# A change to a kernel

A Trainium2 kernel in raw Bass for eight cores. Each change is traced through the code before it is run; then its result is given, and at the end why.

## The inputs

From the reference program:

~~~python
kernel_name = 'mk_seq_preln_d1_jaxref_1024_d74f6b'
def setup_inputs(seed: int = 0):
    np.random.seed(seed)
    _w = jnp.asarray
    def _L0_attn_setup():
        import math
        import jax, jax.numpy as jnp
        import numpy as np
        HEADS = 16
        REL_WINDOW = 128
        key = jax.random.key(seed)
        k1, k2, k3, k4, k5 = jax.random.split(key, 5)
        b, s, d = (2, 2048, 1024)
        hd = d // HEADS
        R = 2 * REL_WINDOW + 1
        return {'x': jax.random.normal(k1, (b, s, d), dtype=jnp.float32), 'Wqkv': jax.random.normal(k2, (3 * d, d), dtype=jnp.float32) * (1.0 / math.sqrt(d)), 'bqkv': jax.random.normal(k3, (3 * d,), dtype=jnp.float32) * 0.02, 'Wr': jax.random.normal(k4, (R, hd), dtype=jnp.float32) * (1.0 / math.sqrt(hd)), 'br': jax.random.normal(k5, (R,), dtype=jnp.float32) * 0.02}
    _L0_attn_in = _L0_attn_setup()
    def _L0_ffn_setup():
        import jax, jax.numpy as jnp
        import numpy as np
        H_DIM, E_DIM = (1024, 512)
        N_SHARED, N_ROUTED, TOP_K = (2, 16, 4)
        B, S = (4, 2048)
        key = jax.random.key(seed)
        ks = jax.random.split(key, 6)
        sc = 1.0 / np.sqrt(H_DIM)
        ec = 1.0 / np.sqrt(E_DIM)
        return {'x': jax.random.normal(ks[0], (B, S, H_DIM), dtype=jnp.float32), 'shared_up': jax.random.uniform(ks[1], (N_SHARED, E_DIM, H_DIM), jnp.float32, -sc, sc), 'shared_down': jax.random.uniform(ks[2], (N_SHARED, H_DIM, E_DIM), jnp.float32, -ec, ec), 'routed_up': jax.random.uniform(ks[3], (N_ROUTED, E_DIM, H_DIM), jnp.float32, -sc, sc), 'routed_down': jax.random.uniform(ks[4], (N_ROUTED, H_DIM, E_DIM), jnp.float32, -ec, ec), 'router_w': jax.random.uniform(ks[5], (N_ROUTED, H_DIM), jnp.float32, -sc, sc)}
    _L0_ffn_in = _L0_ffn_setup()
    _d = {
        "L0_attn_x": _L0_attn_in["x"],
        "L0_attn_Wqkv": _L0_attn_in["Wqkv"],
        "L0_attn_bqkv": _L0_attn_in["bqkv"],
        "L0_attn_Wr": _L0_attn_in["Wr"],
        "L0_attn_br": _L0_attn_in["br"],
        "L0_ffn_shared_up": _L0_ffn_in["shared_up"],
        "L0_ffn_shared_down": _L0_ffn_in["shared_down"],
        "L0_ffn_routed_up": _L0_ffn_in["routed_up"],
        "L0_ffn_routed_down": _L0_ffn_in["routed_down"],
        "L0_ffn_router_w": _L0_ffn_in["router_w"],
    }
    _x0 = _d["L0_attn_x"]
    _d["L0_attn_x"] = jax.random.normal(jax.random.fold_in(jax.random.key(seed), 1), (4, 4096, 1024), dtype=_x0.dtype)
    del _x0
    return _d
~~~

## The kernel

This version passes the check below. Parts that the changes do not touch are left out, as marked.

~~~python
import contextlib
import numpy as np
import ml_dtypes
import concourse.bass as bass
import concourse.mybir as mybir
from concourse.bass_utils import run_bass_kernel_spmd
F32 = mybir.dt.float32
BF16 = mybir.dt.bfloat16
AF = mybir.ActivationFunctionType
ALU = mybir.AluOpType
AX = mybir.AxisListType
BF = ml_dtypes.bfloat16
H, HD, D, S, NQ = 16, 64, 1024, 4096, 2048
NKC, NQT, NE, ED = 32, 16, 18, 512
NG = 32
EPS = 1e-5
MSLACK = 24.0
VR, VL, VO, VB = 0, 1, 2, 3
def band_piece(kc, qt):
    p = (kc if kc != 31 else -1) - qt + 1
    return p if 0 <= p < 3 else None
BAND = (20, 22, 24, 26, 28, 30)
def kc_at(c):
    q4, i = 4 * (c // NKC % 4), c % NKC
    if i in BAND:
        return (q4 - 1 + BAND.index(i)) % NKC
    return (q4 + 5 + i - sum(b < i for b in BAND)) % NKC
def rp_step(g, j):
    return (2 if g == 0 else 22 if g == 1 else (g - 1) * NKC + 13) + 2 * j
def score_banks():
    qk, rp, had, k = {}, {}, [None] * 3, 0
    for c in range(NG * NKC):
        n = 3 if c < (NG - 1) * NKC else 2
        k = k % n
        qk[c] = (k, had[k])
        had[k] = ("exp", c)
        k += 1
        for g in (0, c // NKC + 1):
            for j in range(4):
                if g < NG and rp_step(g, j) == c:
                    k = k % n
                    rp[g, j] = (k, had[k])
                    had[k] = ("rp", g, j)
                    k += 1
    return qk, rp, had[2]
def up_at(th, e, i):
    if e < 2:
        return th * 144 + i // 4 * 8 + e * 4 + i % 4
    return th * 144 + e * 8 + i
def down_at(th, e, i):
    if e < 2:
        return th * 288 + i // 8 * 16 + e * 8 + i % 8
    return th * 288 + e * 16 + i
def q_spans(qblk, kc):
    out = []
    for j in range(4):
        qt = qblk * 4 + j
        if band_piece(kc, qt) is not None:
            v = VB
        elif kc >= 16:
            v = VO
        else:
            v = VR if kc > qt else VL
        if out and out[-1][2] == v:
            out[-1][1] = j + 1
        else:
            out.append([j, j + 1, v])
    return out
def build_program():
    nc = bass.Bass("TRN2", target_bir_lowering=False)
    es = contextlib.ExitStack()
    din = lambda n, s, dt=F32: nc.dram_tensor(n, s, dt, kind="ExternalInput")
# ... lines 73 to 84 left out
    out_d = nc.dram_tensor("out", [D, NQ], F32, kind="ExternalOutput")
    k_hbm = nc.dram_tensor("k_hbm", [8, 128, S], BF16)
    q_hbm = nc.dram_tensor("q_hbm", [8, 128, NQ], BF16)
    v_hbm = nc.dram_tensor("v_hbm", [NKC, 128, D], BF16)
    e_hbm = nc.dram_tensor("e_hbm", [2, 64, NQ], BF16)
    gate_hbm = nc.dram_tensor("gate_hbm", [2, 16, 1024], BF16)
    rp_hbm = nc.dram_tensor("rp_hbm", [2, 8, 128, 512], BF16)
    sbt = lambda n, s, dt: es.enter_context(nc.sbuf_tensor(n, s, dt))
    x_own = sbt("x_own", [128, 16384], F32)
    big1 = sbt("big1", [128, 24576], BF16)
    f32s = sbt("f32s", [128, 8192], F32)
# ... lines 96 to 113 left out
    wrt_sb = sbt("wrt_sb", [128, 128], BF16)
    rowbf = sbt("rowbf", [128, 2048], BF16)
    X_B = bass.AP(x_own, 0, [[16384, 128], [1, 16384]]).bitcast(BF16)
    B1_F = bass.AP(big1, 0, [[24576, 128], [1, 24576]]).bitcast(F32)
    F32S_B = bass.AP(f32s, 0, [[8192, 128], [1, 8192]]).bitcast(BF16)
    wq, wk, wv = [X_B[:, i * 8192:(i + 1) * 8192] for i in range(3)]
    xslab = [x_own[:, 12288:16384], B1_F[:, 4096:8192]]
    xlnsl = [big3[:, 0:4096], big3[:, 4096:8192], big1[:, 0:4096]]
    T1 = f32c[:, 0:1024]
# ... lines 123 to 128 left out
    vstage = [F32S_B[:, 6144 + i * 1024:7168 + i * 1024] for i in range(2)]
    xsq = [F32S_B[:, 8192 + i * 512:8704 + i * 512] for i in range(2)]
    ebf = F32S_B[0:64, 8192:12288]
    kaug = [[big1[:, (b * 2 + hh) * 4096:(b * 2 + hh + 1) * 4096] for hh in range(2)]
            for b in range(2)]
    qaug = [[big1[:, 16384 + (b * 2 + hh) * 2048:16384 + (b * 2 + hh + 1) * 2048]
             for hh in range(2)] for b in range(2)]
    vaug = [F32S_B[:, b * 6144:(b + 1) * 6144] for b in range(2)]
    rpsb = F32S_B[:, 12288:16384]
    pos = [big3[:, b * 3072:(b + 1) * 3072] for b in range(2)]
    pch = [bfc[:, i * 1024:(i + 1) * 1024] for i in range(4)]
    osb = [edgt[:, 0:512], edgt[:, 512:1024]]
    rec = edgt[:, 1024:1536]
    onm = edgt[:, 1536:2048]
    ptmp = f32c[:, 0:128]
    xln2 = [big1[:, 0:8192], big1[:, 8192:16384]]
    act = [big3[:, 0:4096], big3[:, 4096:8192]]
    wup = [F32S_B[:, 0:4096], F32S_B[:, 12288:16384]]
    wdn = [big1[:, 16384:20480], F32S_B[:, 6144:10240]]
    gateT = [big1[0:16, 20480:21504], big1[0:16, 21504:22528]]
    gbc = [bfc[:, 0:1024], bfc[:, 1024:2048]]
    route = bass.AP(bfc, 0, [[4096, 128], [1, 4096]]).bitcast(F32)[:, 1024:2048]
    W0, W1, W2, KEEP = [route[:, i * 128:(i + 1) * 128].rearrange("p (t e) -> p t e", t=8)
                        for i in range(4)]
    MX, SM = route[:, 512:520], route[:, 520:528]
# ... lines 154 to 156 left out
    BC2e = [f32c[:, 1536:2048] if blk == 1 else f32c[:, 3584:4096] for blk in range(4)]
    xsqe = [rowbf[:, i * 512:(i + 1) * 512] for i in range(4)]
    SP = [es.enter_context(nc.psum_tensor("SP0", [128, 1024], F32)),
          es.enter_context(nc.psum_tensor("SP1", [128, 1024], F32))]
    OA = es.enter_context(nc.psum_tensor("OA", [128, 512], F32))
    OB = es.enter_context(nc.psum_tensor("OB", [128, 512], F32))
    SP.append(es.enter_context(nc.psum_tensor("SP2", [128, 1024], F32)))
    PP = [SP[2][:, 0:512], SP[2][:, 512:1024]]
    qk_bank, rp_bank, st_had = score_banks()
    OO = [OA, OB]
    VP = SP[0]
    UP = [SP[0][:, 0:512], SP[0][:, 512:1024]]
    DN = [SP[1][:, 0:512], SP[1][:, 512:1024], OA[:, :], OB[:, :]]
    NRM = SP[1][0:64, 0:512]
    EDP = SP[1][0:64, 512:1024]
    def sems(names):
        return [es.enter_context(nc.semaphore(n)) for n in names.split()]
    d_const, d_w, d_wk, d_wq, d_wv, d_br, d_xo, d_e = sems(
        "d_const d_w d_wk d_wq d_wv d_br d_xo d_e")
    d_x = sems("d_x0 d_x1")
    d_vst = sems("d_vst0 d_vst1")
# ... lines 178 to 185 left out
    d_v = sems("d_v0 d_v1")
    d_va = sems("d_va0 d_va1 d_va2")
    d_q = sems("d_q0 d_q1")
    d_er = sems("d_er0 d_er1")
    d_pos = sems("d_pos0 d_pos1")
    d_rpw, t_rp, v_rp, v_patch = sems("d_rpw t_rp v_rp v_patch")
    t_qk, s_exp, t_pv, t_oa, v_oa, v_ob, v_epf = sems("t_qk s_exp t_pv t_oa v_oa v_ob v_epf")
    d_wrt, d_gst, d_out = sems("d_wrt d_gst d_out")
    d_gb = sems("d_gb0 d_gb1")
    d_wu = sems("d_wu0 d_wu1")
    d_wd = sems("d_wd0 d_wd1")
    v_c2, v_q2, s_c2, s_q2, t_s2, v_st2, v_var2, s_rs2, v_x2 = sems(
        "v_c2 v_q2 s_c2 s_q2 t_s2 v_st2 v_var2 s_rs2 v_x2")
    t_lg, v_lg, s_ex, v_g, t_gt, v_gt = sems("t_lg v_lg s_ex v_g t_gt v_gt")
    t_u, s_u, v_ac, t_d, v_d = sems("t_u s_u v_ac t_d v_d")
    pr_base = [16 * s if s < 4 else 64 + 8 * (s - 4) for s in range(9)]
    def sync_x(E, s_i):
        E.dma_start(out=xslab[s_i % 2].rearrange("p (c q) -> p c q", c=8),
                    in_=bass.AP(xT, s_i * 512, [[S, 128], [128 * S, 8], [1, 512]])
                    ).then_inc(d_x[s_i % 2], 16)
    def sync_q_rows(E, g):
        b, ch, q0 = g % 2, g // 4, (g % 4) * 512
        for hh in range(2):
            E.dma_start(out=qaug[b][hh][0:64, :].rearrange("p (v q) -> p v q", v=4),
                        in_=bass.AP(q_hbm, (ch * 128 + hh * 64) * NQ + q0,
                                    [[NQ, 64], [0, 4], [1, 512]])).then_inc(d_q[b], 16)
    def sync_e_store(E, blk):
        E.wait_ge(v_e, blk + 1)
        E.dma_start(out=bass.AP(e_hbm, blk * 512, [[NQ, 64], [64 * NQ, 2], [1, 512]]),
                    in_=ebf.rearrange("p (n q) -> p n q", n=2)[:, :, blk * 512:(blk + 1) * 512]
                    ).then_inc(d_e, 16)
    def sync_e_rows(E, g):
        b, ch, q0 = g % 2, g // 4, (g % 4) * 512
        E.wait_ge(d_e, 16 * min(g + 1, 4))
        for hh in range(2):
            E.dma_start(out=qaug[b][hh][64:66, :].rearrange("p (v q) -> p v q", v=4),
                        in_=bass.AP(e_hbm, (ch * 2 + hh) * NQ + q0,
                                    [[64 * NQ, 2], [16 * NQ, 4], [1, 512]])
                        ).then_inc(d_er[b], 16)
    def sync_pos(E, g):
        b = g % 2
        E.wait_ge(v_rp, 8 * (g + 1))
        E.dma_start(out=bass.AP(rp_hbm, b * 8 * 128 * 512,
                                [[512, 128], [128 * 512, 8], [1, 512]]),
                    in_=rpsb.rearrange("p (n r) -> p n r", n=8)).then_inc(d_rpw, 16)
        E.wait_ge(d_rpw, 16 * (g + 1))
        E.dma_start(out=pos[b].rearrange("p (n k) -> p n k", n=8),
                    in_=bass.AP(rp_hbm, b * 8 * 128 * 512 + 128,
                                [[511, 128], [128 * 512, 8], [1, 384]])
                    ).then_inc(d_pos[b], 16)
    def sync_x_own(E, c):
        if c:
            E.wait_ge(d_xo, 16 * c)
        E.dma_start(out=x_own[:, c * 2048:(c + 1) * 2048],
                    in_=xT.ap()[c * 128:(c + 1) * 128, 0:2048]).then_inc(d_xo, 16)
    def sync_gates(E, th):
        E.wait_ge(v_gt, 2 * (th + 1))
        E.dma_start(out=gate_hbm.ap()[th], in_=gateT[th]).then_inc(d_gst, 16)
        E.wait_ge(d_gst, 16 * (th + 1))
        for r_i in range(th * 16, th * 16 + 16):
            if r_i >= 2:
                E.wait_ge(v_ac, 8 * (r_i - 1))
            E.dma_start(out=gbc[r_i % 2], in_=bass.AP(gate_hbm, r_i * 1024, [[0, 128], [1, 1024]])
                        ).then_inc(d_gb[r_i % 2], 16)
    def sync_program(E):
        sync_x(E, 0)
        for dst, s in ((iden_bf[:, :], iden_i.ap()), (iota_sb[:, :], iota_i.ap()),
# ... lines 253 to 257 left out
                       (f32c[0:1, 3072:3584], brpad_i.ap())):
            E.dma_start(out=dst, in_=s).then_inc(d_const, 16)
        sync_x(E, 1)
        E.wait_ge(v_rows0, 1)
        E.dma_start(out=wraug[66:67, :], in_=rowbf[0:1, 1024:1536]).then_inc(d_br, 16)
        E.dma_start(out=wraug[67:68, :], in_=rowbf[0:1, 1536:2048]).then_inc(d_br, 16)
        E.wait_ge(v_xln, 1)
        sync_x(E, 2)
        for s_i in range(8):
# ... lines 267 to 276 left out
            for tc in range(4):
                kc = s_i * 4 + tc
                if s_i == 7 and tc == 2:
                    sync_e_store(E, 0)
                E.wait_ge(v_v, 2 * kc + 2)
                E.dma_start(out=v_hbm.ap()[kc], in_=vstage[kc % 2]).then_inc(d_vst[kc % 2], 16)
                if tc == 2 and s_i + 3 < 8:
                    E.wait_ge(v_xln, s_i + 2)
# ... lines 285 to 297 left out
        for i in range(4):
            E.wait_ge(d_kst[i], 16 * 24)
        for g in range(1, NG - 1):
            E.wait_ge(t_qk, NKC * g)
            sync_q_rows(E, g + 1)
            sync_e_rows(E, g + 1)
# ... lines 304 to 306 left out
        for th in range(2):
            if th == 0:
                sync_gates(E, 0)
            for i in range(16):
# ... lines 311 to 313 left out
                E.dma_start(out=out_d.ap()[c * 128:(c + 1) * 128, q0:q0 + 512],
                            in_=x_own[:, c * 2048 + q0:c * 2048 + q0 + 512]).then_inc(d_out, 16)
            if th == 0:
                sync_gates(E, 1)
        E.wait_ge(d_out, 16 * 32)
    def gpsimd_k_load(E, ch):
        for hh in range(2):
            E.dma_start(out=kaug[ch % 2][hh][0:64, :],
                        in_=k_hbm.ap()[ch, hh * 64:(hh + 1) * 64, :]).then_inc(d_k[ch % 2], 16)
    def gpsimd_v_load(E, ch, lo, hi, sem):
        va = vaug[ch % 2].rearrange("p (k c) -> p k c", c=192)
        for hh in range(2):
            E.dma_start(out=va[:, lo:hi, hh * 128:hh * 128 + 64],
                        in_=bass.AP(v_hbm, lo * 128 * D + ch * 128 + hh * 64,
                                    [[D, 128], [128 * D, hi - lo], [1, 64]])
                        ).then_inc(sem, 16)
    def gpsimd_program(E):
        E.dma_start(out=wraug[0:64, :], in_=wrpadT.ap()).then_inc(d_w, 16)
        E.dma_start(out=wedge[:, :].rearrange("p (f c) -> p f c", f=8),
                    in_=wedge_i.ap()).then_inc(d_w, 16)
        E.dma_start(out=wrt_sb[:, :].rearrange("p (c r) -> p c r", c=8),
                    in_=bass.AP(wrtT, 0, [[16, 128], [128 * 16, 8], [1, 16]])).then_inc(d_wrt, 16)
        for dst, src, sem in ((wk, wkT, d_wk), (wq, wqT, d_wq), (wv, wvT, d_wv)):
            for c in range(8):
                E.dma_start(out=dst[:, c * 1024:(c + 1) * 1024],
                            in_=src.ap()[c * 128:(c + 1) * 128, :]).then_inc(sem, 16)
        E.memset(big1[64:68, 16384:24576], 1.0)
# ... lines 341 to 344 left out
        E.wait_ge(d_vst[1], 16 * 8)
        gpsimd_v_load(E, 0, 0, 16, d_va[0])
        E.wait_ge(t_v, 48)
        E.memset(big1[64:66, 0:8192], 1.0)
# ... lines 349 to 353 left out
        E.wait_ge(d_vst[1], 16 * 14)
        gpsimd_v_load(E, 0, 16, 28, d_va[1])
        E.wait_ge(d_kst[0], 16 * 23)
        gpsimd_k_load(E, 0)
        E.wait_ge(d_vst[0], 16 * 16)
        E.wait_ge(d_vst[1], 16 * 16)
        gpsimd_v_load(E, 0, 28, 32, d_va[2])
        for i in range(4):
            E.wait_ge(d_kst[i], 16 * 24)
        E.wait_ge(d_e, 64)
        E.memset(vaug[1].rearrange("p (k c) -> p k c", c=192)[:, :, 64:128], 1.0)
        E.drain().then_inc(p_ones, 1)
        for ch in range(1, 8):
            if ch >= 2:
                E.wait_ge(t_pv, 4 * NKC * (ch - 1))
            gpsimd_k_load(E, ch)
            gpsimd_v_load(E, ch, 0, 32, d_v[ch % 2])
        for th in range(2):
            for e in range(NE):
                n = th * NE + e
                if n == 0:
                    E.wait_ge(t_pv, 28 * NKC)
                elif n == 1:
                    E.wait_ge(d_rpw, 16 * NG)
                    E.wait_ge(v_patch, 16)
                else:
                    E.wait_ge(t_u, up_at((n - 2) // NE, (n - 2) % NE, 7) + 1)
                E.dma_start(out=wup[e % 2].rearrange("p (c q) -> p c q", c=8),
                            in_=bass.AP(wupT, e * D * ED, [[ED, 128], [128 * ED, 8], [1, ED]])
                            ).then_inc(d_wu[e % 2], 16)
                if n == 0:
                    E.wait_ge(t_qk, 31 * NKC)
                elif n == 1:
                    E.wait_ge(t_pv, NG * NKC)
                else:
                    E.wait_ge(t_d, down_at((n - 2) // NE, (n - 2) % NE, 15) + 1)
                E.dma_start(out=wdn[e % 2].rearrange("p (c q) -> p c q", c=4),
                            in_=bass.AP(wdnT, e * D * ED, [[D, 128], [128 * D, 4], [1, D]])
                            ).then_inc(d_wd[e % 2], 16)
    def mm(E, dst, lhsT, rhs, start, stop):
        return E.matmul(dst, lhsT, rhs, start=start, stop=stop, skip_group_check=True)
    def tensor_norms(E, s_i, j):
        g = pr_base[s_i] + j
# ... lines 397 to 411 left out
    def tensor_stats(E, s_i, c):
        n = s_i * 8 + c
        if c == 0 and s_i:
            E.wait_ge(v_st, s_i)
        E.wait_ge(s_cast, n + 1)
        mm(E, OA[:, :], mean_bf[:, :], xlnsl[s_i % 3][:, c * 512:(c + 1) * 512], c == 0, c == 7)
        E.wait_ge(s_sq, n + 1)
        mm(E, OB[:, :], mean_bf[:, :], xsq[c % 2], c == 0, c == 7).then_inc(t_sq, 1)
    def tensor_bank(E, had):
        if had is not None and had[0] == "exp":
            E.wait_ge(s_exp, had[1] + 1)
        elif had is not None:
            E.wait_ge(v_rp, had[1] * 8 + had[2] * 2 + 2)
    def tensor_rp(E, g, jr):
        k, had = rp_bank[g, jr]
        tensor_bank(E, had)
        for r in (2 * jr, 2 * jr + 1):
            j = r % 4
            mm(E, SP[k][:, r % 2 * 512:r % 2 * 512 + 257],
               qaug[g % 2][r // 4][0:68, VB * 512 + j * 128:VB * 512 + (j + 1) * 128],
               wraug[0:68, 128:385], True, True).then_inc(t_rp, 1)
    def tensor_qk(E, c):
        g, kc = c // NKC, kc_at(c)
        b, qblk = g % 2, g % 4
        spans = q_spans(qblk, kc)
        k, had = qk_bank[c]
        tensor_bank(E, had)
        for hh in range(2):
            k_t = kaug[(g // 4) % 2][hh][0:66, kc * 128:(kc + 1) * 128]
            bank = SP[k][:, hh * 512:(hh + 1) * 512]
            for lo, hi, v in spans:
                r = mm(E, bank[:, lo * 128:hi * 128], k_t,
                       qaug[b][hh][0:66, v * 512 + lo * 128:v * 512 + hi * 128],
                       True, v != VB)
                if v == VB:
                    for j in range(lo, hi):
                        col = (hh * 4 + j) * 384 + band_piece(kc, qblk * 4 + j) * 128
                        r = mm(E, bank[:, j * 128:(j + 1) * 128], pos[b][:, col:col + 128],
                               iden_bf[:, :], False, j == hi - 1)
        r.then_inc(t_qk, 1)
    def tensor_pv(E, c):
        g, i, kc = c // NKC, c % NKC, kc_at(c)
        E.wait_ge(s_exp, c + 1)
        ch = g // 4
        va = vaug[ch % 2]
        if c < NKC and kc in (5, 16, 31):
            E.wait_ge(d_va[(5, 16, 31).index(kc)], 32)
        if c % (4 * NKC) == 0 and ch:
            E.wait_ge(d_v[ch % 2], 32 * ((ch + 1) // 2))
        for hh in range(2):
            if i == 0 and g:
                E.wait_ge(v_oa if hh == 0 else v_ob, g)
            r = mm(E, OO[hh][:, :], va[:, kc * 192 + hh * 64:kc * 192 + hh * 64 + 128],
                   pch[c % 4][:, hh * 512:(hh + 1) * 512], i == 0, i == NKC - 1)
            if hh == 0 and i == NKC - 1:
                r.then_inc(t_oa, 1)
        r.then_inc(t_pv, 1)
    def tensor_stats2(E, blk, c):
        n = blk * 8 + c
        E.wait_ge(v_c2 if blk < 2 else s_c2, n % 16 + 1)
        mm(E, PP[0], mean_bf[:, :],
           xln2[blk // 2][:, c * 1024 + blk % 2 * 512:c * 1024 + blk % 2 * 512 + 512],
           c == 0, c == 7)
        E.wait_ge(v_q2 if blk < 2 else s_q2, n % 16 + 1)
        mm(E, PP[1], mean_bf[:, :], xsqe[c % 4], c == 0, c == 7).then_inc(t_s2, 1)
    def tensor_logits(E, th):
        for tc in range(8):
            for dc in range(8):
                r = mm(E, PP[0][:, tc * 16:(tc + 1) * 16],
                       xln2[th][:, dc * 1024 + tc * 128:dc * 1024 + (tc + 1) * 128],
                       wrt_sb[:, dc * 16:(dc + 1) * 16], dc == 0, dc == 7)
        r.then_inc(t_lg, 1)
    def tensor_gates(E, th):
        E.wait_ge(v_g, th + 1)
        for tc in range(8):
            r = mm(E, PP[tc // 4][0:16, tc % 4 * 128:(tc % 4 + 1) * 128],
                   scb[:, tc * 16:(tc + 1) * 16], iden_bf[:, :], True, True)
        r.then_inc(t_gt, 1)
    def tensor_up(E, th, e, i):
        ec, jp = (i % 4, i // 4) if e < 2 else (i // 2, i % 2)
        n, u = th * NE + e, up_at(th, e, i)
        if i == 0:
            E.wait_ge(d_wu[e % 2], 16 * (n // 2 + 1))
        if u >= 2:
            E.wait_ge(s_u, u - 1)
        for dc in range(8):
            r = mm(E, UP[u % 2], wup[e % 2][:, dc * 512 + ec * 128:dc * 512 + (ec + 1) * 128],
                   xln2[th][:, dc * 1024 + jp * 512:dc * 1024 + (jp + 1) * 512],
                   dc == 0, dc == 7)
        r.then_inc(t_u, 1)
    def tensor_down(E, th, e, i):
# ... lines 503 to 510 left out
        if d == 2:
            E.wait_ge(v_oa, NG)
            E.wait_ge(v_ob, NG)
        if d >= 4:
            E.wait_ge(v_d, d - 3)
# ... lines 516 to 520 left out
    def tensor_program(E):
        E.wait_ge(v_rows0, 1)
        for jp in range(2):
            mm(E, VP[:, jp * 512:(jp + 1) * 512], ones_bf[0:1, :],
               rowbf[0:1, jp * 512:(jp + 1) * 512], True, True)
        mm(E, PP[0][0:64, :], ones_bf[0:1, 0:64], rowbf[0:1, 1024:1536], True, True)
        E.wait_ge(v_wr2, 1)
        mm(E, PP[1][0:64, :], ones_bf[0:64, 0:64], sqr[0][0:64, :],
# ... lines 529 to 532 left out
        for s_i in range(8):
# ... lines 534 to 575 left out
        E.wait_ge(s_pr, 96)
        E.wait_ge(v_nk, 8)
        E.wait_ge(d_br, 32)
        for c in range(NG * NKC):
            g, i, kc = c // NKC, c % NKC, kc_at(c)
            qblk, ch = g % 4, g // 4
            if i == 0:
                E.wait_ge(d_q[g % 2], 32 * (g // 2 + 1))
                E.wait_ge(d_er[g % 2], 32 * (g // 2 + 1))
                if qblk == 0:
                    E.wait_ge(p_ones, 2 if ch == 0 else 4)
                    E.wait_ge(d_k[ch % 2], 32 * (ch // 2 + 1))
            if i == BAND[0]:
                E.wait_ge(d_pos[g % 2], 16 * (g // 2 + 1))
            if qblk == 0 and kc == 31:
                E.wait_ge(v_patch, 2 * ch + 1)
            if qblk == 3 and kc == 16:
                E.wait_ge(v_patch, 2 * ch + 2)
            tensor_qk(E, c)
            for gr in (0, g + 1):
                for jr in range(4):
                    if gr < NG and c == rp_step(gr, jr):
                        if jr == 0:
                            E.wait_ge(d_q[gr % 2], 32 * (gr // 2 + 1))
                            E.wait_ge(d_er[gr % 2], 32 * (gr // 2 + 1))
                        tensor_rp(E, gr, jr)
            if g == NG - 1 and 2 <= i < 10:
                if i == 2:
                    tensor_bank(E, st_had)
                tensor_stats2(E, 0, i - 2)
            if g == NG - 1 and 17 <= i < 25:
                if i == 17:
                    E.wait_ge(v_st2, 1)
                tensor_stats2(E, 1, i - 17)
            if c >= 3 and not (g and i == 3):
                if g and i == 4:
                    tensor_pv(E, c - 4)
                tensor_pv(E, c - 3)
        for c in range(NG * NKC - 3, NG * NKC):
            tensor_pv(E, c)
        for th in range(2):
# ... lines 617 to 660 left out
        for i in range(16):
            tensor_down(E, 1, NE - 1, i)
    def vector_rp(E, g):
        for r in range(8):
            n = g * 8 + r
            E.wait_ge(t_rp, n + 1)
            if r == 0 and g:
                E.wait_ge(d_rpw, 16 * g)
            lg = SP[rp_bank[g, r // 2][0]][:, r % 2 * 512:r % 2 * 512 + 257]
            E.tensor_copy(rpsb[:, r * 512 + 128:r * 512 + 385], lg)
            E.tensor_copy(rpsb[:, r * 512:r * 512 + 128], lg[:, 0:1].to_broadcast([128, 128]))
            E.tensor_copy(rpsb[:, r * 512 + 385:(r + 1) * 512],
                          lg[:, 256:257].to_broadcast([128, 127]))
            E.drain().then_inc(v_rp, 1)
    def vector_patch(E, g):
        if g % 4 in (0, 3):
            j, p, ecol, col = (0, 0, 384, 0) if g % 4 == 0 else (3, 2, 128, 1)
            E.drain()
            for hh in range(2):
                E.tensor_copy(scal[:, 24 + hh:25 + hh],
                              rpsb[:, (hh * 4 + j) * 512 + ecol:(hh * 4 + j) * 512 + ecol + 1])
            E.drain()
            E.wait_ge(d_pos[g % 2], 16 * (g // 2 + 1))
            for hh in range(2):
                at = (hh * 4 + j) * 384 + p * 128
                E.tensor_scalar(ptmp, pos[g % 2][:, at:at + 128], scal[:, 24 + hh:25 + hh],
                                nbr[:, col:col + 1], ALU.subtract, ALU.mult)
                E.drain()
                E.tensor_scalar(pos[g % 2][:, at:at + 128], ptmp, scal[:, 24 + hh:25 + hh],
                                None, ALU.add)
                E.drain()
            E.drain().then_inc(v_patch, 1)
    def vector_ln(E, s_i, k):
        b = s_i % 2
        if k == 0:
            E.wait_ge(t_sq, (s_i + 1) * 8)
            E.tensor_copy(BC1, OA[:, :])
            E.drain()
            E.tensor_mul(BC2, BC1, BC1)
            E.drain()
        elif k == 1:
            E.tensor_sub(BC2, OB[:, :], BC2)
            E.drain().then_inc(v_st, 1)
            E.tensor_scalar(BC2, BC2, 1.0, EPS, ALU.mult, ALU.add)
            E.drain()
        elif k == 2:
            E.reciprocal(BC2[:, 0:256], BC2[:, 0:256])
        elif k == 3:
            E.reciprocal(BC2[:, 256:512], BC2[:, 256:512])
            E.drain().then_inc(v_var, 1)
        else:
            c = (k - 4) // 2 * 2
            t3 = T1.rearrange("p (c q) -> p c q", c=2)
            if k % 2 == 0:
                E.tensor_sub(t3, xslab[b][:, c * 512:(c + 2) * 512].rearrange(
                    "p (c q) -> p c q", c=2), BC1.unsqueeze(1).to_broadcast([128, 2, 512]))
                E.drain()
            else:
                if k == 5:
                    E.wait_ge(s_rs, s_i + 1)
                E.tensor_mul(xlnsl[s_i % 3][:, c * 512:(c + 2) * 512].rearrange(
                    "p (c q) -> p c q", c=2), t3, BC2.unsqueeze(1).to_broadcast([128, 2, 512]))
                E.drain()
                if k == 11:
                    E.drain().then_inc(v_xln, 1)
    def vector_bias_rows(E, blk, steps=range(4)):
        lo, hi = blk * 512, (blk + 1) * 512
        ET = f32c[0:64, lo:hi]
        for k in steps:
            if k == 0:
                E.tensor_scalar(ET, sqn[:, lo:hi], scal[0:64, 18:19], scal[0:64, 5:6],
                                ALU.mult, ALU.add)
                E.drain()
            elif k == 1:
                E.tensor_sub(ET, edg[:, lo:hi], ET)
                E.drain()
            elif k == 2:
                E.tensor_copy(ebf[:, lo:hi], ET)
                E.drain()
            else:
                E.tensor_sub(ebf[:, 2048 + lo:2048 + hi], ET, ebf[:, lo:hi])
                E.drain().then_inc(v_e, 1)
    def vector_finish(E, g):
        E.reciprocal(rec[0:64, :], osb[0][64:128, :])
        E.reciprocal(rec[64:128, :], osb[1][0:64, :])
        E.drain()
        E.tensor_mul(onm[0:64, :], osb[0][0:64, :], rec[0:64, :])
        E.tensor_mul(onm[64:128, :], osb[1][64:128, :], rec[64:128, :])
        E.drain()
        if g % 4 == 0:
            E.wait_ge(d_xo, 16 * (g // 4 + 1))
        dst = x_own[:, (g // 4) * 2048 + (g % 4) * 512:(g // 4) * 2048 + (g % 4) * 512 + 512]
        E.tensor_add(dst, dst, onm)
        E.drain().then_inc(v_epf, 1)
    def vector_out(E, g):
        E.wait_ge(t_oa, g + 1)
        E.tensor_copy(osb[0], OA[:, :]).then_inc(v_oa, 1)
        E.wait_ge(t_pv, NKC * (g + 1))
        E.tensor_copy(osb[1], OB[:, :]).then_inc(v_ob, 1)
        E.drain()
    def vector_cast2(E, blk, lo, hi):
        for c in range(lo, hi):
            n = blk * 8 + c
            x_c = x_own[:, c * 2048 + blk * 512:c * 2048 + (blk + 1) * 512]
            E.tensor_copy(xln2[0][:, c * 1024 + blk * 512:c * 1024 + (blk + 1) * 512],
                          x_c).then_inc(v_c2, 1)
            if n >= 4:
                E.wait_ge(t_s2, n - 3)
            E.tensor_mul(xsqe[c % 4], x_c, x_c).then_inc(v_q2, 1)
    def vector_ln2(E, blk, k):
        if k == 0:
            E.wait_ge(t_s2, (blk + 1) * 8)
            E.tensor_copy(BC1e[blk], PP[0])
            E.drain()
            E.tensor_mul(BC2e[blk], BC1e[blk], BC1e[blk])
            E.drain()
        elif k == 1:
            E.tensor_sub(BC2e[blk], PP[1], BC2e[blk])
            E.drain().then_inc(v_st2, 1)
            E.tensor_scalar(BC2e[blk], BC2e[blk], 1.0, EPS, ALU.mult, ALU.add)
            E.drain()
        elif k == 2:
            E.reciprocal(BC2e[blk][:, 0:256], BC2e[blk][:, 0:256])
        elif k == 3:
            E.reciprocal(BC2e[blk][:, 256:512], BC2e[blk][:, 256:512])
            E.drain().then_inc(v_var2, 1)
        else:
            c = (k - 4) // 2 * 2
            t3 = T1e.rearrange("p (c q) -> p c q", c=2)
            x3 = x_own[:, :].rearrange("p (c q) -> p c q", c=8)
            o3 = xln2[blk // 2].rearrange("p (c q) -> p c q", c=8)
            if k % 2 == 0:
                E.tensor_sub(t3, x3[:, c:c + 2, blk * 512:(blk + 1) * 512],
                             BC1e[blk].unsqueeze(1).to_broadcast([128, 2, 512]))
                E.drain()
            else:
                if k == 5:
                    E.wait_ge(s_rs2, blk + 1)
                E.tensor_mul(o3[:, c:c + 2, blk % 2 * 512:blk % 2 * 512 + 512], t3,
                             BC2e[blk].unsqueeze(1).to_broadcast([128, 2, 512]))
                E.drain()
                if k == 11:
                    E.drain().then_inc(v_x2, 1)
    def vector_route(E, th, k):
        wide = lambda a: a.unsqueeze(2).to_broadcast([128, 8, 16])
        if k == 0:
# ... lines 807 to 811 left out
            E.drain().then_inc(v_lg, 1)
        elif k == 1:
            E.wait_ge(s_ex, th + 1)
            E.reduce_sum(SM, W1, axis=AX.X)
            E.drain()
            E.reciprocal(MX, SM)
            E.drain()
            E.tensor_mul(W1, W1, wide(MX))
# ... lines 820 to 822 left out
            E.drain()
        elif k < 6:
            E.reduce_max(MX, W0, axis=AX.X)
            E.drain()
# ... lines 827 to 844 left out
    def vector_gateT(E, th):
        E.wait_ge(t_gt, th + 1)
        for jp in range(2):
            E.tensor_copy(gateT[th][:, jp * 512:(jp + 1) * 512],
                          PP[jp][0:16, :]).then_inc(v_gt, 1)
    def vector_act(E, th, e, i):
        ec, jp = i // 2, i % 2
        n, r_i = th * NE + e, th * 16 + e - 2
        if i == 0:
            E.wait_ge(d_gb[r_i % 2], 16 * (r_i // 2 + 1))
            if n >= 2:
                E.wait_ge(t_d, down_at((n - 2) // NE, (n - 2) % NE, 15) + 1)
        E.wait_ge(s_u, up_at(th, e, i) + 1)
        E.tensor_mul(act[e % 2][:, ec * 1024 + jp * 512:ec * 1024 + (jp + 1) * 512],
                     gel[(r_i * 8 + i) % 4], gbc[r_i % 2][:, jp * 512:(jp + 1) * 512]
                     ).then_inc(v_ac, 1)
    def vector_down(E, th, e, i):
        hc, jp = (i % 8, i // 8) if e < 2 else (i // 2, i % 2)
        d = down_at(th, e, i)
        at = hc * 2048 + th * 1024 + jp * 512
        E.wait_ge(t_d, d + 1)
        E.tensor_add(x_own[:, at:at + 512], x_own[:, at:at + 512], DN[d % 4]).then_inc(v_d, 1)
    def vector_program(E):
        E.wait_ge(d_const, 9 * 16)
# ... lines 869 to 871 left out
        E.tensor_scalar(bk8_sb[:, :], bk8_sb[:, :], 0.125, None, ALU.mult)
        E.tensor_copy(rowbf[0:1, 0:1024], f32c[0:1, 2048:3072])
        E.tensor_copy(rowbf[0:1, 1024:1536], f32c[0:1, 3072:3584])
        E.drain()
        E.tensor_sub(rowbf[0:1, 1536:2048], f32c[0:1, 3072:3584], rowbf[0:1, 1024:1536])
        E.drain().then_inc(v_rows0, 1)
        E.wait_ge(d_w, 32)
# ... lines 879 to 895 left out
        for s_i in range(8):
            n_g = pr_base[s_i + 1] - pr_base[s_i]
            for u in range(n_g + 8):
# ... lines 899 to 917 left out
                    if g >= 4:
                        E.wait_ge(t_nrm, g - 3)
                    E.tensor_mul(sqr[g % 4], kst[g % 4], kst[g % 4]).then_inc(v_sqp, 1)
                else:
                    h = u - n_g
                    kc, jp = s_i * 4 + h // 2, h % 2
                    E.wait_ge(t_v, s_i * 8 + h + 1)
                    if kc >= 2:
                        E.wait_ge(d_vst[kc % 2], 16 * (kc // 2))
                    E.tensor_add(vstage[kc % 2][:, jp * 512:(jp + 1) * 512],
                                 VP[:, jp * 512:(jp + 1) * 512],
                                 bVbc[:, jp * 512:(jp + 1) * 512]).then_inc(v_v, 1)
                if s_i == 7 and 11 <= u < 15:
                    vector_bias_rows(E, 0, [u - 11])
                k = u - 9 if s_i == 0 else u
                if s_i + 1 < 8 and 0 <= k < 12:
                    vector_ln(E, s_i + 1, k)
        vector_bias_rows(E, 1)
        vector_rp(E, 0)
        vector_bias_rows(E, 2)
        vector_bias_rows(E, 3)
        for g in range(NG - 2):
            if g == 0:
                vector_patch(E, 0)
            vector_rp(E, g + 1)
            vector_patch(E, g + 1)
            vector_out(E, g)
            vector_finish(E, g)
        vector_rp(E, NG - 1)
        E.wait_ge(t_qk, 28 * NKC)
        vector_cast2(E, 0, 0, 4)
        vector_out(E, NG - 2)
        vector_cast2(E, 0, 4, 8)
        for k in range(4):
            vector_ln2(E, 0, k)
        vector_patch(E, NG - 1)
        vector_cast2(E, 1, 0, 8)
        for k in range(4, 12):
            vector_ln2(E, 0, k)
        for k in range(4):
            vector_ln2(E, 1, k)
        vector_finish(E, NG - 2)
        vector_out(E, NG - 1)
        for k in range(4, 12):
            vector_ln2(E, 1, k)
        for th in range(2):
            if th:
                for i in range(16):
                    vector_down(E, 0, NE - 1, i)
            for e in range(2):
                for i in range(8):
                    vector_down(E, th, e, i)
            if th == 0:
                for k in range(7):
                    vector_route(E, 0, k)
            for i in range(8, 16):
                vector_down(E, th, 0, i)
            if th == 0:
                vector_gateT(E, 0)
            for i in range(8, 16):
                vector_down(E, th, 1, i)
            for e in range(2, NE):
                for i in range(8):
                    vector_act(E, th, e, i)
                    if th == 0 and i % 2:
                        if e in (6, 7, 8):
                            vector_ln2(E, 2, (e - 6) * 4 + i // 2)
                        if e in (10, 11, 12):
                            vector_ln2(E, 3, (e - 10) * 4 + i // 2)
                        if e in (14, 15) and (e - 14) * 4 + i // 2 < 7:
                            vector_route(E, 1, (e - 14) * 4 + i // 2)
                if th == 0 and e == NE - 1:
                    vector_gateT(E, 1)
                if th == 0 and e == 2:
                    vector_finish(E, NG - 1)
                if e > 2:
                    for i in range(16):
# ... lines 995 to 997 left out
    def scalar_stats(E, s_i, c):
        n = s_i * 8 + c
        if c == 0:
            E.wait_ge(d_x[s_i % 2], 16 * (s_i // 2 + 1))
            if s_i >= 3:
                E.wait_ge(t_v, 8 * (s_i - 2))
        x_c = xslab[s_i % 2][:, c * 512:(c + 1) * 512]
        E.copy(xlnsl[s_i % 3][:, c * 512:(c + 1) * 512], x_c).then_inc(s_cast, 1)
        if n >= 2:
            E.wait_ge(t_sq, n - 1)
        E.square(xsq[c % 2], x_c).then_inc(s_sq, 1)
    def scalar_rstd(E, s_i):
        E.wait_ge(v_var, s_i + 1)
        E.sqrt(BC2, BC2).then_inc(s_rs, 1)
    def scalar_cast2(E, blk):
        for c in range(8):
            n = blk * 8 + c
            x_c = x_own[:, c * 2048 + blk * 512:c * 2048 + (blk + 1) * 512]
            E.copy(xln2[1][:, c * 1024 + blk % 2 * 512:c * 1024 + blk % 2 * 512 + 512],
                   x_c).then_inc(s_c2, 1)
            E.wait_ge(t_s2, n - 3)
            E.square(xsqe[c % 4], x_c).then_inc(s_q2, 1)
    def scalar_rstd2(E, blk):
        E.wait_ge(v_var2, blk + 1)
        E.sqrt(BC2e[blk], BC2e[blk]).then_inc(s_rs2, 1)
    def scalar_route(E, th):
        E.wait_ge(v_lg, th + 1)
        E.activation(W1, W0, AF.Exp).then_inc(s_ex, 1)
    def scalar_gelu(E, th, e, i):
        ec, jp = (i % 4, i // 4) if e < 2 else (i // 2, i % 2)
        n, u = th * NE + e, up_at(th, e, i)
        E.wait_ge(t_u, u + 1)
        if e < 2:
            if n >= 2 and i == 0:
                E.wait_ge(t_d, down_at((n - 2) // NE, (n - 2) % NE, 15) + 1)
            dst = act[e % 2][:, ec * 1024 + jp * 512:ec * 1024 + (jp + 1) * 512]
        else:
            at = (th * 16 + e - 2) * 8 + i
            if at >= 4:
                E.wait_ge(v_ac, at - 3)
            dst = gel[at % 4]
        E.activation(dst, UP[u % 2], AF.Gelu).then_inc(s_u, 1)
    def scalar_program(E):
        E.wait_ge(v_mx, 1)
# ... lines 1042 to 1046 left out
        for s_i in range(8):
# ... lines 1048 to 1070 left out
                    E.wait_ge(t_nrm, pr_base[s_i] + 16)
                    E.sqrt(sqn[:, s_i * 512:(s_i + 1) * 512], NRM).then_inc(s_nq, 1)
        E.wait_ge(v_km, 1)
        E.sqrt(scal[0:64, 17:18], scal[0:64, 16:17]).then_inc(s_km, 1)
        E.activation(scal[0:1, 20:21], ones_bf[0:1, 0:1], AF.Exp)
        for c in range(NG * NKC):
            E.wait_ge(t_qk, c + 1)
            if c >= 4:
                E.wait_ge(t_pv, c - 3)
            E.activation(pch[c % 4], SP[qk_bank[c][0]][:, :], AF.Exp).then_inc(s_exp, 1)
            if c == (NG - 1) * NKC + 17:
                scalar_rstd2(E, 0)
        scalar_rstd2(E, 1)
        for th in range(2):
            for i in range(4):
                scalar_gelu(E, th, 0, i)
            for i in range(4):
                scalar_gelu(E, th, 1, i)
            if th == 0:
                scalar_route(E, 0)
            for e in range(2):
                for i in range(4, 8):
                    scalar_gelu(E, th, e, i)
            for e in range(2, NE):
                if th == 0 and e in (7, 11):
                    scalar_rstd2(E, 2 if e == 7 else 3)
                for i in range(8):
                    scalar_gelu(E, th, e, i)
                    if th == 0 and e == 14 and i == 4:
# ... lines 1100 to 1108 left out
    es.close()
    return nc
_CACHE = {}
def _prep_core_inputs(inputs, c):
# ... lines 1113 to 1115 left out
    if key not in _CACHE:
        Wqkv = np.asarray(inputs["L0_attn_Wqkv"]).reshape(16, 3, 64, 1024)
        WQ = Wqkv[:, 0].reshape(1024, 1024)
        WK = Wqkv[:, 1].reshape(1024, 1024)
        WV = Wqkv[:, 2].reshape(1024, 1024)
# ... lines 1121 to 1168 left out
    d.update(xT=xTc, wedge=wedge, bedge=bedge, nbr=nbr)
    return d
_NC = None
def kernel(**inputs):
    global _NC
    in_maps = [_prep_core_inputs(inputs, c) for c in range(8)]
    if _NC is None:
        _NC = build_program()
# ... lines 1177 to 1185 left out
~~~

## The check

Each version is built for the chip and then run in the instruction-level simulator with its race detector on. The run must end, and the outputs must be finite and agree with the reference within bounds. A version can fail by a data race, a semaphore race, a deadlock, NaN or inf, wrong values, a read of memory that it has not written, or a refusal by the build. The simulator fills memory that was never written with NaN and refuses most reads of bytes that still belong to an earlier tile. The race detector takes semaphore waits and drains, with what follows from them, as order. Queue order serves between TensorE's matmuls and transposes, except in the row-tile case below; on another engine it does not order a compute instruction's write after an earlier compute instruction's read, whatever the distance. It also counts as data races, when nothing orders them, two engines on one PSUM bank and 32-partition quadrant, reads included; two matmuls from different row tiles of one tiling mode into one bank and quadrant; and two Pool instructions in which different Q7 cores both read or both write the same 16 partitions, the cores being counted from each operand's start partition. A wait on an engine's compute instruction covers its earlier compute instructions. Most reads of SBUF or PSUM bytes last written under another tensor's name are refused, padding included.

## Change 1, to the kernel above

~~~diff
--- before.py
+++ after.py
@@ -19,14 +19,15 @@
 def band_piece(kc, qt):
     p = (kc if kc != 31 else -1) - qt + 1
     return p if 0 <= p < 3 else None
-BAND = (20, 22, 24, 26, 28, 30)
+def band_steps(g):
+    return (26, 27, 28, 29, 30, 31) if g == 0 else (12, 13, 14, 20, 22, 30)
 def kc_at(c):
-    q4, i = 4 * (c // NKC % 4), c % NKC
-    if i in BAND:
-        return (q4 - 1 + BAND.index(i)) % NKC
-    return (q4 + 5 + i - sum(b < i for b in BAND)) % NKC
+    q4, i, band = 4 * (c // NKC % 4), c % NKC, band_steps(c // NKC)
+    if i in band:
+        return (q4 - 1 + band.index(i)) % NKC
+    return (q4 + 5 + i - sum(b < i for b in band)) % NKC
 def rp_step(g, j):
-    return (2 if g == 0 else 22 if g == 1 else (g - 1) * NKC + 13) + 2 * j
+    return (3 * j if g == 0 else 12 + 3 * j if g == 1 else (g - 1) * NKC + (14, 17, 21, 24)[j])
 def score_banks():
     qk, rp, had, k = {}, {}, [None] * 3, 0
     for c in range(NG * NKC):
@@ -138,6 +139,8 @@
     pos = [big3[:, b * 3072:(b + 1) * 3072] for b in range(2)]
     pch = [bfc[:, i * 1024:(i + 1) * 1024] for i in range(4)]
     osb = [edgt[:, 0:512], edgt[:, 512:1024]]
+    ROW_F = bass.AP(rowbf, 0, [[2048, 128], [1, 2048]]).bitcast(F32)
+    osb_last = [ROW_F[:, 0:512], ROW_F[:, 512:1024]]
     rec = edgt[:, 1024:1536]
     onm = edgt[:, 1536:2048]
     ptmp = f32c[:, 0:128]
@@ -364,8 +367,7 @@
         E.memset(vaug[1].rearrange("p (k c) -> p k c", c=192)[:, :, 64:128], 1.0)
         E.drain().then_inc(p_ones, 1)
         for ch in range(1, 8):
-            if ch >= 2:
-                E.wait_ge(t_pv, 4 * NKC * (ch - 1))
+            E.wait_ge(t_pv, max(4 * (ch - 1), 1) * NKC)
             gpsimd_k_load(E, ch)
             gpsimd_v_load(E, ch, 0, 32, d_v[ch % 2])
         for th in range(2):
@@ -454,8 +456,8 @@
         E.wait_ge(s_exp, c + 1)
         ch = g // 4
         va = vaug[ch % 2]
-        if c < NKC and kc in (5, 16, 31):
-            E.wait_ge(d_va[(5, 16, 31).index(kc)], 32)
+        if c < NKC and kc in (5, 16, 28):
+            E.wait_ge(d_va[(5, 16, 28).index(kc)], 32)
         if c % (4 * NKC) == 0 and ch:
             E.wait_ge(d_v[ch % 2], 32 * ((ch + 1) // 2))
         for hh in range(2):
@@ -585,7 +587,7 @@
                 if qblk == 0:
                     E.wait_ge(p_ones, 2 if ch == 0 else 4)
                     E.wait_ge(d_k[ch % 2], 32 * (ch // 2 + 1))
-            if i == BAND[0]:
+            if i == band_steps(g)[0]:
                 E.wait_ge(d_pos[g % 2], 16 * (g // 2 + 1))
             if qblk == 0 and kc == 31:
                 E.wait_ge(v_patch, 2 * ch + 1)
@@ -672,14 +674,17 @@
             E.tensor_copy(rpsb[:, r * 512 + 385:(r + 1) * 512],
                           lg[:, 256:257].to_broadcast([128, 127]))
             E.drain().then_inc(v_rp, 1)
-    def vector_patch(E, g):
+    def vector_edges(E, g):
         if g % 4 in (0, 3):
-            j, p, ecol, col = (0, 0, 384, 0) if g % 4 == 0 else (3, 2, 128, 1)
+            j, ecol = (0, 384) if g % 4 == 0 else (3, 128)
             E.drain()
             for hh in range(2):
                 E.tensor_copy(scal[:, 24 + hh:25 + hh],
                               rpsb[:, (hh * 4 + j) * 512 + ecol:(hh * 4 + j) * 512 + ecol + 1])
             E.drain()
+    def vector_patch(E, g):
+        if g % 4 in (0, 3):
+            j, p, col = (0, 0, 0) if g % 4 == 0 else (3, 2, 1)
             E.wait_ge(d_pos[g % 2], 16 * (g // 2 + 1))
             for hh in range(2):
                 at = (hh * 4 + j) * 384 + p * 128
@@ -740,23 +745,32 @@
             else:
                 E.tensor_sub(ebf[:, 2048 + lo:2048 + hi], ET, ebf[:, lo:hi])
                 E.drain().then_inc(v_e, 1)
-    def vector_finish(E, g):
-        E.reciprocal(rec[0:64, :], osb[0][64:128, :])
-        E.reciprocal(rec[64:128, :], osb[1][0:64, :])
-        E.drain()
-        E.tensor_mul(onm[0:64, :], osb[0][0:64, :], rec[0:64, :])
-        E.tensor_mul(onm[64:128, :], osb[1][64:128, :], rec[64:128, :])
-        E.drain()
-        if g % 4 == 0:
-            E.wait_ge(d_xo, 16 * (g // 4 + 1))
-        dst = x_own[:, (g // 4) * 2048 + (g % 4) * 512:(g // 4) * 2048 + (g % 4) * 512 + 512]
-        E.tensor_add(dst, dst, onm)
-        E.drain().then_inc(v_epf, 1)
+    def vector_finish(E, g, steps=range(4)):
+        o = osb if g < NG - 1 else osb_last
+        for k in steps:
+            if k == 0:
+                E.reciprocal(rec[0:64, :], o[0][64:128, :])
+            elif k == 1:
+                E.reciprocal(rec[64:128, :], o[1][0:64, :])
+                E.drain()
+            elif k == 2:
+                E.tensor_mul(onm[0:64, :], o[0][0:64, :], rec[0:64, :])
+                E.tensor_mul(onm[64:128, :], o[1][64:128, :], rec[64:128, :])
+                E.drain()
+            else:
+                if g % 4 == 0:
+                    E.wait_ge(d_xo, 16 * (g // 4 + 1))
+                at = (g // 4) * 2048 + (g % 4) * 512
+                E.tensor_add(x_own[:, at:at + 512], x_own[:, at:at + 512], onm)
+                E.drain().then_inc(v_epf, 1)
     def vector_out(E, g):
+        o = osb if g < NG - 1 else osb_last
         E.wait_ge(t_oa, g + 1)
-        E.tensor_copy(osb[0], OA[:, :]).then_inc(v_oa, 1)
+        if g == NG - 1:
+            E.wait_ge(t_s2, 16)
+        E.tensor_copy(o[0], OA[:, :]).then_inc(v_oa, 1)
         E.wait_ge(t_pv, NKC * (g + 1))
-        E.tensor_copy(osb[1], OB[:, :]).then_inc(v_ob, 1)
+        E.tensor_copy(o[1], OB[:, :]).then_inc(v_ob, 1)
         E.drain()
     def vector_cast2(E, blk, lo, hi):
         for c in range(lo, hi):
@@ -927,23 +941,27 @@
                     E.tensor_add(vstage[kc % 2][:, jp * 512:(jp + 1) * 512],
                                  VP[:, jp * 512:(jp + 1) * 512],
                                  bVbc[:, jp * 512:(jp + 1) * 512]).then_inc(v_v, 1)
-                if s_i == 7 and 11 <= u < 15:
-                    vector_bias_rows(E, 0, [u - 11])
+                if s_i == 7 and 11 <= u < 14:
+                    vector_bias_rows(E, 0, ([0], [1, 2], [3])[u - 11])
                 k = u - 9 if s_i == 0 else u
                 if s_i + 1 < 8 and 0 <= k < 12:
                     vector_ln(E, s_i + 1, k)
         vector_bias_rows(E, 1)
         vector_rp(E, 0)
+        vector_edges(E, 0)
         vector_bias_rows(E, 2)
         vector_bias_rows(E, 3)
         for g in range(NG - 2):
+            vector_rp(E, g + 1)
             if g == 0:
                 vector_patch(E, 0)
-            vector_rp(E, g + 1)
+            vector_edges(E, g + 1)
+            vector_out(E, g)
+            vector_finish(E, g, [0, 1])
             vector_patch(E, g + 1)
-            vector_out(E, g)
-            vector_finish(E, g)
+            vector_finish(E, g, [2, 3])
         vector_rp(E, NG - 1)
+        vector_edges(E, NG - 1)
         E.wait_ge(t_qk, 28 * NKC)
         vector_cast2(E, 0, 0, 4)
         vector_out(E, NG - 2)
@@ -954,11 +972,8 @@
         vector_cast2(E, 1, 0, 8)
         for k in range(4, 12):
             vector_ln2(E, 0, k)
-        for k in range(4):
-            vector_ln2(E, 1, k)
-        vector_finish(E, NG - 2)
         vector_out(E, NG - 1)
-        for k in range(4, 12):
+        for k in range(12):
             vector_ln2(E, 1, k)
         for th in range(2):
             if th:
@@ -979,6 +994,8 @@
             for e in range(2, NE):
                 for i in range(8):
                     vector_act(E, th, e, i)
+                    if th == 0 and e == 3 and i % 2:
+                        vector_finish(E, NG - 2, [i // 2])
                     if th == 0 and i % 2:
                         if e in (6, 7, 8):
                             vector_ln2(E, 2, (e - 6) * 4 + i // 2)
@@ -1010,6 +1027,7 @@
         E.wait_ge(v_var, s_i + 1)
         E.sqrt(BC2, BC2).then_inc(s_rs, 1)
     def scalar_cast2(E, blk):
+        E.wait_ge(v_epf, NG)
         for c in range(8):
             n = blk * 8 + c
             x_c = x_own[:, c * 2048 + blk * 512:c * 2048 + (blk + 1) * 512]
@@ -1080,10 +1098,11 @@
             E.activation(pch[c % 4], SP[qk_bank[c][0]][:, :], AF.Exp).then_inc(s_exp, 1)
             if c == (NG - 1) * NKC + 17:
                 scalar_rstd2(E, 0)
-        scalar_rstd2(E, 1)
         for th in range(2):
             for i in range(4):
                 scalar_gelu(E, th, 0, i)
+            if th == 0:
+                scalar_rstd2(E, 1)
             for i in range(4):
                 scalar_gelu(E, th, 1, i)
             if th == 0:
~~~

### Trace

1. Inventory, in diff order.
 - `band_steps`/`kc_at`: key-chunk order per group; band at steps 26..31 in group 0, else 12,13,14,20,22,30.
 - `rp_step`: positions of the relative-position matmuls, hence `score_banks` over SP0..SP2.
 - `osb_last`: two fp32 views of `rowbf`.
 - Gpsimd: ch 1 loads now wait t_pv 32.
 - `tensor_pv`: third d_va wait moves from kc 31 to kc 28; in `tensor_program` the d_pos wait moves with the first band step.
 - `vector_edges` splits from `vector_patch` (scal 24, 25; rpsb).
 - `vector_finish` takes steps; `vector_out` for group 31 uses `osb_last` and waits t_s2 16.
 - Bias rows 0 at u 11..13; vector order changes; finish of group 30 moves to expert 3.
 - `scalar_cast2` waits v_epf 32; `scalar_rstd2(1)` follows four gelus.

2. Does `kc_at` stay a permutation? Group 0: i=0..25 gives kc 5..30, then 31,0,1,2,3,4. Group 1 (q4=4): i=0..11 gives 9..20, i=12..14 gives 3,4,5, i=15 gives 4+5+15-3=21, and i=30 gives kc 8. There are 26 non-band values q4+5..q4+30 and six band values q4-1..q4+4, all 32. `band_piece` is non-None exactly for those six, so the masks agree.

3. V loads in group 0: `gpsimd_v_load` ranges are 0..16, 16..28, 28..32. Consumption goes 5..15, then 16 (waits d_va[1]), then 28 (waits d_va[2]) before 29, 30, 31; kc 0..4 lie under d_va[0], waited at kc 5. The moved wait matches the new order.

4. `score_banks` and `tensor_program` use the same order: qk(c), then rp. Group 0 has rp(0) at 0,3,6,9 and rp(1) at 12,15,18,21; later groups have 14,17,21,24. The first items are qk0 in SP0, rp(0,0) in SP1, qk1 in SP2. SP1 was formerly first taken by qk1, also with `had` None, and no wait stood between c=0 and c=1. Does rp(0,0) lose an order it got from `s_exp` 1? It reads wraug; the tensor queue waits d_br 32 and d_er[0] 32, the latter following v_e 1, which the vector engine raises after its `E.wait_ge(d_w, 32)` and the setup. SP1's norm readers come before v_nk 8 and v_e 1 as far as printed; `tensor_norms` is partly left out.

5. Bank reuse: an item takes the bank of three items earlier, or two qk earlier in group 31. Where that item was a qk, qk(c) thus needs at most exp(c-2), which needs pv(c-6), issued even past the skip at i=3; where it was an rp, qk(c) needs v_rp. At the three-to-two switch `k % 2` may pick a bank last used by c-2; the recorded `had` covers it. The final bank parity may change, yet the last `tensor_pv` waits s_exp 1024 before any printed use of SP0 by experts.

6. Can group 0 deadlock? Vector: rp(0), edges(0), bias rows 2 and 3, rp(1), patch(0). rp(1) needs tensor steps 12..21, d_rpw 16 and qaug[1]; e_rows(1) needs v_e 2, given by bias rows 1 before rp(0). kc 31 now stands at i=26, after 21, so patch(0) can arrive. Part of sync's order is left out, but each input it could wait for (v_e 4, v_rp 8) precedes vector's rp(1).

7. Later groups: the loop at g does rp(g+1), edges(g+1), out(g), finish steps 0,1, patch(g+1), finish 2,3. out(g) needs t_pv 32(g+1), given at i=2 of group g+1. With qblk 0, tensor needs the patch at i=12; with qblk 3 at i=30. Both lie after 2, and rp(g+2) starts at 14, by when vector is free. No cycle follows.

8. Edge scalars: edges(g+1) reads rpsb after rp(g+1) drains, and before rp(g+2) overwrites it. scal 24/25 of group 3 mod 4 is used by its patch before edges of the next group writes. edges(31) is early and patch(31) late; the printed code between writes no scal. `vector_patch` lost its leading drain; its predecessors are rp, finish step 1 and ln2(0,3), each ending in a drain, and edges ends in one too.

9. pos reuse: sync_pos(g+1) waits v_rp 8(g+2), which follows tensor rp in group g, after all group g-1 qk reads. The rp_hbm half is reused behind tensor's d_pos wait of that group (26 in group 0, against rp(2) at 46). Ordered.

10. `osb_last`: 1024 fp32 fill 2048 bf16, same tensor `rowbf`, overlapping all of xsqe. Could TensorE still read xsqe? `E.wait_ge(t_s2, 16)` covers all stats of blocks 0 and 1. Vector's own xsqe writes were drained in ln2(0). Next writer is the scalar square; `E.wait_ge(v_epf, NG)` holds it until both deferred finishes drained. PSUM-to-SBUF fp32 copies are legal.

11. Finish of group 30 at e=3, i=1,3,5,7: osb is intact because group 31 no longer uses it. Finish(31) at e=2 uses rec/onm and drains before. Step 3 adds to x_own 15360:15872, the th=1 half, which th=0 downs do not touch. T1e and BC1e are left out, but the earlier order ran ln2 and route with osb live, so they cannot share osb. gel is active beside xsqe, so not in rowbf either.

12. Does the new v_epf wait deadlock? Vector reaches 32 after act(0,3,7), needing expert 3 gelus. The call of `scalar_cast2` is left out; ln2(2,0) at e=6 and rstd2 at e=7 allow placement after expert 3. No printed line settles it.

13. `scalar_rstd2(1)` after gelus u 0..3: these use jp=0, block 0 only, whose v_x2 precedes vector_out(31). Vector ln2(1,5) then gets s_rs2 2 once t_u reaches 4. Tensor's wait before these ups is left out; `up_at` puts the jp=0 halves of both experts first. `tensor_down` at d=2 needs v_oa 32, raised before ln2(1).

14. Bias rows 0 finish at u=13, before sync's e store blocks stores of kc 30; vector at u=14 needs d_vst of kc 29, already issued. Gpsimd ch 1 needs t_pv 32, reached early in group 1, and group 4 is its first user.

15. Weighing: no printed fault. The riskiest new access is the fp32 store into rowbf over xsqe, closed by `E.wait_ge(t_s2, 16)` in front and `E.wait_ge(v_epf, NG)` behind. The remaining doubt is the unseen placement of scalar_cast2 and of the first v_x2 wait, where a deadlock would be the form. The forecast is a pass.

Verdict before the run: it passes the check (chance of passing: 82 in 100).

### Result

The version passed the check.

## Why change 1 passed

A near version failed with a data race:

~~~text
RaceCondition: Single-core race (core 0)
READ(f32s) without proper synchronization with prior op WRITE(f32s) that updates d_va2 to 16, but this READ only waited on d_va2 >= 0. The prior op is SDMA packets on SWDGE queue 0 (qPoolDynamic) engines 0,1,2,3,4,5,6,7,8,9,10,11,12,13,14,15 (#33 on engine 0).
Prior Instruction I-862 :  PL DMACopy out=[dt.bfloat16@f32s_set+5376:[[16384, 128], [192, 4], [1, 64]]] in=[dt.bfloat16@v_hbm_set+3670016:[[1024, 128], [131072, 4], [1, 64]]] queue=qPoolDynamic mode=Copy oob_is_err=True cce_op=AluOpType.bypass single_packet=False ant_dge_precooked=False  update:S[d_va2]+=16
[cut]
~~~

From that version to this one:

~~~diff
--- before.py
+++ after.py
@@ -457,6 +457,6 @@
         ch = g // 4
         va = vaug[ch % 2]
-        if c < NKC and kc in (5, 16, 31):
-            E.wait_ge(d_va[(5, 16, 31).index(kc)], 32)
+        if c < NKC and kc in (5, 16, 28):
+            E.wait_ge(d_va[(5, 16, 28).index(kc)], 32)
         if c % (4 * NKC) == 0 and ch:
             E.wait_ge(d_v[ch % 2], 32 * ((ch + 1) // 2))
~~~

The easiest place to break was the third V load of group 0. `gpsimd_v_load(E, 0, 28, 32, d_va[2])` fills kc 28 to 31, and `tensor_pv` waits for it only at one named kc.

In the kernel before the change, kc 31 came at i = 20 and kc 28 only at i = 27, so a wait at kc 31 covered all four chunks. With `band_steps(0)` at 26 to 31, group 0 runs kc 5 to 30 at i = 0 to 25 and kc 31 at i = 26. Chunks 28, 29 and 30, at i = 23 to 25, would then be read before that wait. `if c < NKC and kc in (5, 16, 28):` puts it at the first chunk of the load.

The near version kept `(5, 16, 31)`. Its message shows the load at f32s+5376 = 28·192, from v_hbm offset 3670016 = 28·128·1024, unordered with a read that "only waited on d_va2 >= 0". The reader is cut off; it is likely the `tensor_pv` matmul of kc 28.

The deciding rule is in the DMA skill page, and the message shows the missing wait: the completion semaphore's full count shows that data has landed, and an intermediate value does not. Two loads of 16 each give the 32 waited for.

On a chip. No chip run of this version is shown, and a pass in the simulator leaves that open.

The trace in hindsight. The forecast was right. Step 3 decided it: it listed the ranges 0..16, 16..28 and 28..32 against the new order and found the wait at kc 28 in front of 29, 30 and 31. It did not work out that a wait left at kc 31 would be too late. The final step ranked the `rowbf` store as the riskiest access instead; `E.wait_ge(t_s2, 16)` and `E.wait_ge(v_epf, NG)` do close it. Steps 4, 6, 11, 12 and 13 rested partly on left-out lines. The pass settles the doubts of steps 12 and 13 over the placement of `scalar_cast2` and of the wait before the first ups, as regards deadlock in the simulator.

To carry over. When a change reorders the chunks a loop consumes, recheck every wait keyed to a named chunk: one that guards a DMA must stand at or before the first chunk of its DMA's range in the new order.
